# A change to a kernel

A Trainium2 kernel in raw Bass. Each change is traced through the code before it is run; then its result is given, and at the end why.

## The inputs

From the reference program:

~~~python
kernel_name = 'mk_xattn_seq_d1_seqx_r4_64a91f'
~~~

The reference program's inputs, by name, type and shape:

~~~text
x: float32 [16, 112, 320]
ctx_2048: float32 [16, 375, 512]
fside_S_0: float32 [112]
L0_xattn_W_q: float32 [320, 320]
L0_xattn_W_k: float32 [512, 320]
L0_xattn_W_v: float32 [512, 320]
L0_xattn_W_k_ip: float32 [512, 320]
L0_xattn_W_v_ip: float32 [512, 320]
L0_xattn_W_out: float32 [320, 320]
L0_xattn_b_out: float32 [320]
~~~

## The kernel

This version passes the check below. Parts that the changes do not touch are left out, as marked.

~~~python
import concourse.bass as bass
from concourse import mybir
from concourse.alu_op_type import AluOpType as ALU
from contextlib import ExitStack
F32 = mybir.dt.float32
F16 = mybir.dt.float16
ACT = mybir.ActivationFunctionType
AX = mybir.AxisListType
B, S, C = 16, 112, 320
T, E = 375, 512
NIP = 4
TX = T - NIP
H = 20
DH = C // H
P = 128
EC = E // P
CC = (C + P - 1) // P
CR = C - (CC - 1) * P
TC = T // 3
NT = 3
TROWS = [min(TC, TX - i * TC) for i in range(NT)]
NG = C // 32
HH = H // 2
VW = DH + 1 + NIP
OW = HH * 2 * VW
HALF_W = OW + HH * NIP
EPS = 1e-12
SEM_SCALE = 0.5
W_UP = 64.0
G_DOWN = 1.0 / 64.0
Q_SCALE = DH ** -0.5
NM = 10
PIECE_Q, PIECES_K, PIECES_V, PIECES_G = 0, (1, 2, 3), (4, 5, 9), (6, 7, 8)
PIECE_TURN_G = PIECES_G[-1]
TURNED_G = 160
G_DIAG = 384
NL = 4
MAKE_STEP = {2 * k: k for k in range(NM)}
NX = 4
PIECES_TEXT, PIECE_X = (0, 1, 2), 3
TURN_STEP = {1: 0, 3: 1, 5: 2, 11: 3}
NF = 4
FINISH_STEP = {13: 0, 15: 1, 17: 2, 18: 3}
VALS_STEP, POW_STEPS, EXP_STEP = 0, (3, 4, 5, 6), 10
SOFT_AT = {(2, 0): 0, (2, 1): 1, (2, 2): 2, (3, 0): 3,
           (8, 0): 4, (8, 1): 5, (8, 2): 6, (9, 0): 7, (9, 1): 8, (9, 2): 9,
           (11, 0): 10, (11, 1): 11, (11, 2): 12, (12, 0): 13}
SOFT_LATER = 1
SOFT = len(SOFT_AT)
SOFT_NORMS, SOFT_ARGS = 4, 10
TEXT_OUT_STEP = 8
K_IP_STEP, RESIDUAL_STEP = 1, 19
POW_HEADS = H // len(POW_STEPS)
AHEAD_VALS_STEP, AHEAD_NORM_STEPS, AHEAD_POW_STEPS = 14, (15, 16, 17, 18), (18, 19)
S_PAD = P
T_PAD = NT * P
def channels(j):
    return P if j < CC - 1 else CR
class Batch:
    def __init__(self, n, odd, pair):
        self.n, self.odd, self.pair = n, odd, pair
    def next(self):
        return Batch(self.n + 1, 1 - self.odd, self.pair + self.odd)
    def last(self):
        return Batch(self.n - 1, 1 - self.odd, self.pair - (1 - self.odd))
def build(nc, x, ctx, mask, w_q, w_k, w_v, w_k_ip, w_v_ip, w_out, b_out, out):
    scratch = nc.dram_tensor("v_ip_scratch", (B * NIP, C), F32, kind="Internal").ap()
    stack = ExitStack()
    with stack:
        def sb(name, shape, dt=F32):
            return stack.enter_context(nc.sbuf_tensor(name, shape, dt))
        def ps(name, shape):
            return stack.enter_context(nc.psum_tensor(name, shape, F32))
        def sem(name):
            return stack.enter_context(nc.semaphore(name))
        ident = sb("ident", [P, P])
        ident_16 = sb("ident_16", [P, P], F16)
# ... lines 78 to 112 left out
        q_hi = sb("q_hi", [P, CC, 2, S_PAD], F16)
        q_lo = sb("q_lo", [P, CC, 2, S_PAD], F16)
        k_st = [sb(f"k_st{i}", [P, NG, T], F16) for i in range(2)]
        q_st = [sb(f"q_st{i}", [P, NG, 2, S_PAD], F16) for i in range(2)]
        gram_hi = [sb(f"gram_hi{i}", [TC, NT, TX], F16) for i in range(2)]
        gram_lo = [sb(f"gram_lo{i}", [TC, NT, TX], F16) for i in range(2)]
        gram_2hi = sb("gram_2hi", [TC, 2, TX], F16)
        val = [sb(f"val{i}", [TC, NT, H, 2 * VW], F16) for i in range(2)]
        low = sb("low", [S, 4])
        prob = sb("prob", [S, 4, T])
        pT_hi = sb("pT_hi", [TC, 2, NT, S_PAD], F16)
        pT_lo = sb("pT_lo", [TC, 2, NT, S_PAD], F16)
        prob_16 = sb("prob_16", [S, 2, TX], F16)
        dual = sb("dual", [S, 2, TX])
        quad_junk = sb("quad_junk", [S, 2, TX])
        quad = [sb(f"quad{i}", [S, H]) for i in range(2)]
# ... lines 129 to 140 left out
        attn_lo = sb("attn_lo", [P, CC, S], F16)
        out_sb = sb("out_sb", [S, C])
        ps_score = [ps(f"ps_score{i}", [P, 512]) for i in range(2)]
        ps_pT = ps("ps_pT", [P, 512])
        ps_gram = [ps(f"ps_gram{i}", [P, 512]) for i in range(2)]
        ps_val = ps("ps_val", [P, 512])
        ps_prep = ps("ps_prep", [P, 512])
        ps_light = ps("ps_light", [P, 512])
# ... lines 149 to 161 left out
        s_prep, s_prep_hi, s_prep_lo, s_part_lo = sem("s_prep"), sem("s_prep_hi"), sem("s_prep_lo"), sem("s_part_lo")
        s_turn, s_turn_hi, s_turn_lo = sem("s_turn"), sem("s_turn_hi"), sem("s_turn_lo")
        s_xbias, s_kip = sem("s_xbias"), sem("s_kip")
        s_score, s_low, s_prob = sem("s_score"), sem("s_low"), sem("s_prob")
        s_pT, s_pT_hi, s_pT_lo = sem("s_pT"), sem("s_pT_hi"), sem("s_pT_lo")
        s_prob_16, s_dual = sem("s_prob_16"), sem("s_dual")
        s_gram, s_val, s_quad, s_half = sem("s_gram"), sem("s_val"), sem("s_quad"), sem("s_half")
        s_ahead = sem("s_ahead")
        s_vals, s_chain, s_soft, s_rn = sem("s_vals"), sem("s_chain"), sem("s_soft"), sem("s_rn")
        s_fin_exp, s_attn_hi = sem("s_fin_exp"), sem("s_attn_hi")
        s_text_out, s_fin, s_fin_ev = sem("s_text_out"), sem("s_fin"), sem("s_fin_ev")
        SETUP_BANKS = (ps_prep, ps_gram[0], ps_gram[1])
        TURN_BANKS = (*ps_score, ps_pT, ps_light)
        block = stack.enter_context(nc.Block())
        def reached(eng, s, value):
            if not (isinstance(value, int) and value <= 0):
                eng.wait_ge(s, value)
        def all_batches(eng, body, tail):
            pairs = B // 2
            body(Batch(0, 0, 0), True, True, False)
# ... lines 182 to 188 left out
        def load_rows(eng, dst, src, s):
            eng.dma_start(dst[:, 0:CC - 1, 0:C], src[0:(CC - 1) * P, :].rearrange("(c p) n -> p c n", p=P)).then_inc(s, 16)
            eng.dma_start(dst[0:CR, CC - 1, 0:C], src[(CC - 1) * P:C, :]).then_inc(s, 16)
# ... lines 192 to 196 left out
        def q_restack(odd, terms):
            return restack(q_st[odd], (q_hi, q_hi, q_lo, q_lo), terms)
        def k_restack(odd, terms):
            return restack(k_st[odd], (k_hi, k_lo, k_hi, k_lo), terms)
        @block.sync
        def _(sp):
            def load_ctx(a):
                sp.wait_ge(s_turn, NX * (a.n - 1) + PIECES_TEXT[-1] + 1)
                sp.dma_start(ctx_sb[:, :, :], ctx[a.n, :, :].rearrange("(c p) e -> p c e", p=TC)).then_inc(s_ctx, 16)
            def load_x(a):
                reached(sp, s_turn, NX * (a.n - 2) + PIECE_X + 1)
                reached(sp, s_xbias, a.n - 1)
                sp.dma_start(x_sb[a.odd][:, 0:C], x[a.n, :, :]).then_inc(s_x[a.odd], 16)
            def stack_kq(a, q_terms=range(4), k_terms=range(4)):
                reached(sp, s_score, H * (a.n - 1))
                sp.wait_ge(s_prep_lo, NM * a.n + PIECE_Q + 1)
                for dst, src in q_restack(a.odd, q_terms):
                    sp.dma_start(dst, src).then_inc(s_qst[a.odd], 16)
                sp.wait_ge(s_prep_lo, NM * a.n + PIECES_K[-1] + 1)
                sp.wait_ge(s_kip, a.n + 1)
                for dst, src in k_restack(a.odd, k_terms):
                    sp.dma_start(dst, src).then_inc(s_kst[a.odd], 16)
            def spread_v_ip():
                sp.wait_ge(s_setup_ev, 4)
                sp.dma_start(scratch[:, :], vip_rows[:, :]).then_inc(s_vip_out, 16)
                sp.wait_ge(s_vip_out, 16)
                sp.wait_ge(s_pool_set, 1)
                vip_view = scratch.rearrange("(n b) c -> n b c", n=NIP)
                for h in range(H):
                    sp.dma_start(vip_diag[h * NIP:(h + 1) * NIP, :, h * DH:(h + 1) * DH],
                                 vip_view[:, :, h * DH:(h + 1) * DH]).then_inc(s_vip_in, 16)
# ... lines 228 to 237 left out
            load_context_weight(sp, 3)
            sp.dma_start(bias_sb[:, :], b_out.partition_broadcast(S)).then_inc(s_small, 16)
            sp.dma_start(mask_sb[:, :], mask.rearrange("(s a) -> s a", a=1)).then_inc(s_small, 16)
            sp.wait_ge(s_const, 3)
            stack_kq(Batch(0, 0, 0), (0, 1), (0, 1, 2))
            load_rows(sp, wo_sb, w_out, s_wo)
            def body(b, prepare, turning, finishing):
                if turning:
                    load_ctx(b.next().next())
                    load_x(b.next().next())
                if isinstance(b.n, int) and b.n == 0:
                    spread_v_ip()
                if prepare:
                    stack_kq(b.next())
            all_batches(sp, body, lambda b: None)
        @block.gpsimd
        def _(pool):
            for x_ in x_sb:
# ... lines 256 to 265 left out
            nc.gpsimd.affine_select(out=head_rows[:, :, :], in_=head_rows[:, :, :], compare_op=ALU.is_ge, fill=0.0,
                                    base=0, pattern=[[-DH, 2], [-2 * DH, 4]], channel_multiplier=1).then_inc(s_fill, 1)
            pool.wait_ge(s_fill, 2)
            nc.gpsimd.affine_select(out=head_rows[:, :, :], in_=head_rows[:, :, :], compare_op=ALU.is_ge, fill=0.0,
                                    base=DH - 1, pattern=[[DH, 2], [2 * DH, 4]], channel_multiplier=-1).then_inc(s_const, 1)
            for t_ in (*text_hi, *text_lo):
                nc.gpsimd.memset(t_[:, :, T:T_PAD], 0.0)
            for t_ in (q_hi, q_lo, pT_hi, pT_lo):
                nc.gpsimd.memset(t_[:, :, :, S:S_PAD], 0.0)
            for t_ in (kip_hi, kip_lo):
                nc.gpsimd.memset(t_[:, CC - 1, :, :], 0.0)
            nc.gpsimd.memset(ident_16[:, :], 0.0).then_inc(s_fill, 1)
            pool.wait_ge(s_fill, 3)
            nc.gpsimd.affine_select(out=ident_16[:, :], in_=ident_16[:, :], compare_op=ALU.not_equal, fill=1.0,
                                    base=0, pattern=[[-1, P]], channel_multiplier=1).then_inc(s_const, 1)
            nc.gpsimd.memset(minus_half[:, :], -0.5)
            nc.gpsimd.memset(ones[:, :], 1.0)
            nc.gpsimd.memset(attn[:, C:CC * P], 0.0)
            nc.gpsimd.memset(prob[:, :, TX:T], 0.0)
            for v in val:
                nc.gpsimd.memset(v[:, :, :, DH:DH + 1], 1.0)
                nc.gpsimd.memset(v[:, :, :, VW + DH:VW + DH + 1], 0.0)
            nc.gpsimd.memset(vip_diag[:, :, :], 0.0).then_inc(s_pool_set, 1)
            def residual(a):
                pool.wait_ge(s_x[a.odd], 16 * (a.pair + 1))
                reached(pool, s_fin_ev, NF * (a.n - 1))
                nc.gpsimd.tensor_tensor(x_bias[a.odd][:, :], x_sb[a.odd][:, 0:C], bias_sb[:, :], ALU.add).then_inc(s_xbias, 1)
            def batch_k_ip(a):
                reached(pool, s_kst[1 - a.odd], 256 * (a.last().pair + 1))
# ... lines 295 to 298 left out
            batch_k_ip(Batch(0, 0, 0))
            pool.wait_ge(s_ipsq, 1)
            pool.wait_ge(s_pool_set, 1)
            nc.gpsimd.tensor_tensor(ip_norm[:, 2:3], ip_norm[:, 1:2], minus_half[0:B * NIP, 0:1], ALU.pow).then_inc(s_pool_set, 1)
            pool.wait_ge(s_small, 32)
            residual(Batch(0, 0, 0))
            def duals(b, h):
                g = H * b.n + h
                pool.wait_ge(s_prob_16, g + 1)
                reached(pool, s_quad, g - 1)
                nc.gpsimd.tensor_tensor(dual[:, h % 2, :], prob[:, h % 4, 0:TX], prob_16[:, h % 2, :], ALU.subtract).then_inc(s_dual, 1)
            def sum_values(f, half):
                pool.wait_ge(s_half, 2 * f.n + half + 1)
                o = half_sb[f.odd][:, half, 0:OW].rearrange("s (h w) -> s h w", w=2 * VW)
                return nc.gpsimd.tensor_tensor(vals[:, half * HH:(half + 1) * HH, :], o[:, :, 0:VW], o[:, :, VW:2 * VW], ALU.add)
# ... lines 314 to 333 left out
            def body(b, prepare, turning, finishing):
                for h in range(H):
                    if h + 1 < H:
                        duals(b, h + 1)
                    elif prepare:
                        duals(b.next(), 0)
                    if finishing:
                        end(b.last(), h)
                    if not prepare and h == AHEAD_VALS_STEP:
                        pool.wait_ge(s_text_out, b.n)
                        pool.wait_ge(s_soft, SOFT * (b.n - 1) + SOFT_ARGS)
                        sum_values(b, 0).then_inc(s_ahead, 1)
                    if not prepare and h in AHEAD_POW_STEPS:
                        pool.wait_ge(s_ahead, 1 + SOFT_NORMS)
                        inverse_roots(AHEAD_POW_STEPS.index(h))
                    if prepare and h == K_IP_STEP:
                        batch_k_ip(b.next())
                    if prepare and h == RESIDUAL_STEP:
                        residual(b.next())
# ... lines 353 to 357 left out
        def _(pe):
            def split3(dst, parts_l, parts_r, chunks):
                n, total = 0, 3 * chunks
                for c in range(chunks):
                    for a, b_ in ((0, 0), (0, 1), (1, 0)):
                        last = nc.tensor.matmul(dst, parts_l(a, c), parts_r(b_, c), start=(n == 0), stop=(n == total - 1))
                        n += 1
                return last
# ... lines 366 to 385 left out
            def make(a, k, banks=(ps_prep,)):
# ... lines 387 to 413 left out
                                      lambda h_, c: (x_hi, x_lo)[h_][0:channels(c), c, :], CC)
                elif k in PIECES_G:
                    i = k - PIECES_G[0]
                    m, n0 = TROWS[i], i * TC
                    hi, lo = text
                    if k == PIECE_TURN_G:
                        g, blocks = gram_hi[a.odd], bank[:, TURNED_G:G_DIAG].bitcast(F16)
                        for n, (r0, c0) in enumerate(((0, 1), (0, 2), (1, 2))):
                            nc.tensor.transpose(blocks[0:TROWS[c0], n * P:n * P + TC], g[:, r0, c0 * TC:c0 * TC + TROWS[c0]], ident_16[0:TC, 0:TC])
                    for e in range(EC):
                        nc.tensor.matmul(bank[:, G_DIAG:G_DIAG + m], hi[:, e, n0:n0 + P], lo[:, e, n0:n0 + m],
                                         start=(e == 0), stop=(e == EC - 1))
# ... lines 426 to 428 left out
                                                    start=(e == 0 and part == 0), stop=(e == EC - 1 and part == 2), skip_group_check=True)
                else:
                    i = PIECES_V.index(k)
                    m, n0 = TROWS[i], i * TC
                    last = split3(bank[:, 0:C], lambda h_, e: text[h_][:, e, n0:n0 + P],
                                  lambda h_, e: w[h_][:, e, 1, :], EC)
                last.then_inc(s_prep, 1)
            def scores(b, h):
                g = H * b.n + h
                if h == 0:
                    pe.wait_ge(s_kst[b.odd], 256 * (b.pair + 1))
                    pe.wait_ge(s_qst[b.odd], 256 * (b.pair + 1))
                reached(pe, s_prob, g - 1)
                nc.tensor.matmul(ps_score[h % 2][:, 0:TX], q_st[b.odd][:, h // 2, h % 2, :], k_st[b.odd][:, h // 2, 0:TX],
                                 start=True, stop=True).then_inc(s_score, 1)
            def transposes(b, h):
                g = H * b.n + h
                pe.wait_ge(s_prob, g + 1)
                reached(pe, s_pT_lo, g)
                for i in range(NT):
                    last = nc.tensor.transpose(ps_pT[0:TC, i * S:(i + 1) * S], prob[:, h % 4, i * TC:(i + 1) * TC],
                                               ident[0:S, 0:S])
                last.then_inc(s_pT, 1)
            def products(b, h):
                g = H * b.n + h
                if h == 0:
                    pe.wait_ge(s_prep_lo, NM * (b.n + 1))
                pe.wait_ge(s_pT_lo, g + 1)
                reached(pe, s_quad, g - 1)
                gh, gl, v = gram_hi[b.odd], gram_lo[b.odd], val[b.odd]
                hh = h % HH
                o = hh * 2 * VW
                def gram_part(i):
                    hi = pT_hi[0:TROWS[i], h % 2, i, :]
                    nc.tensor.matmul(ps_gram[h % 2][:, 0:TX], hi, gh[0:TROWS[i], i, :], start=(i == 0), stop=False, skip_group_check=True)
                    last = nc.tensor.matmul(ps_gram[h % 2][:, i * TC:TX], hi, gl[0:TROWS[i], i, i * TC:TX], start=False,
                                            stop=(i == NT - 1), skip_group_check=True)
                    if i == NT - 1:
                        last.then_inc(s_gram, 1)
                def val_part(i):
                    r = TROWS[i]
                    nc.tensor.matmul(ps_val[:, o:o + 2 * VW], pT_hi[0:r, h % 2, i, :], v[0:r, i, h, :], start=(i == 0), stop=False,
                                     skip_group_check=True)
                    nc.tensor.matmul(ps_val[:, o:o + VW], pT_lo[0:r, h % 2, i, :], v[0:r, i, h, 0:VW], start=False,
                                     stop=(i == NT - 1), skip_group_check=True)
                if hh == 0:
                    for i in range(NT):
                        gram_part(i)
                    reached(pe, s_half, 2 * b.n + h // HH)
                    for i in range(NT):
                        val_part(i)
                else:
                    for i in range(NT):
                        gram_part(i)
                        val_part(i)
                nc.tensor.matmul(ps_val[:, OW + hh * NIP:OW + (hh + 1) * NIP], q_st[b.odd][:, h // 2, h % 2, :],
                                 k_st[b.odd][:, h // 2, TX:T], start=True, stop=True, skip_group_check=True).then_inc(s_val, 1)
# ... lines 486 to 536 left out
            light_bank_free(2 * NX, 0)
            nc.tensor.matmul(ps_light[0:S, 0:64], ones[:, :], ip_diag[:, :], start=True, stop=True).then_inc(s_setup_pe, 1)
            scores(start, 0)
            scores(start, 1)
            make(start, NM - 1, SETUP_BANKS)
            transposes(start, 0)
            scores(start, 2)
            pe.wait_ge(s_prep_lo, NM)
            pe.wait_ge(s_setup_ev, 5)
            def body(b, prepare, turning, finishing):
                turned, finished = (NX * (b.n + 2) if turning else NX * B), (NF * (b.n - 1) if finishing else 0)
                for h in range(H):
                    if h + 3 < H:
                        scores(b, h + 3)
                    elif prepare:
                        scores(b.next(), h + 3 - H)
                    if h + 1 < H:
                        transposes(b, h + 1)
                    elif prepare:
                        transposes(b.next(), 0)
                    products(b, h)
                    if prepare and h in MAKE_STEP:
                        make(b.next(), MAKE_STEP[h])
                    if turning and h in TURN_STEP:
                        light_bank_free(turned, finished)
                        turn(b.next().next(), TURN_STEP[h])
                        turned = turned + 1
                    if finishing and h in FINISH_STEP:
                        light_bank_free(turned, finished)
                        finish(b.last(), FINISH_STEP[h])
                        finished = finished + 1
# ... lines 568 to 573 left out
        def _(act):
# ... lines 575 to 584 left out
            def make_hi(a, k, banks=(ps_prep,)):
                bank = banks[k % len(banks)]
                act.wait_ge(s_prep, NM * a.n + k + 1)
                if k in PIECES_K:
                    j = k - PIECES_K[0]
                    if j == 0:
                        reached(act, s_kst[1 - a.odd], 256 * (a.last().pair + 1))
                    m = channels(j)
                    last = nc.scalar.activation(k_hi[0:m, j, 0:TX], bank[0:m, 0:TX], ACT.Copy, scale=1.0 / W_UP)
                elif k == PIECE_Q:
                    reached(act, s_qst[1 - a.odd], 256 * (a.last().pair + 1))
                    for e in range(2):
                        last = nc.scalar.activation(q_hi[:, :, e, 0:S], bank[:, 0:CC * S].rearrange("p (c s) -> p c s", s=S),
                                                    ACT.Copy, scale=q_mask[:, e:e + 1])
                elif k in PIECES_G:
                    i = k - PIECES_G[0]
                    m, n0 = TROWS[i], i * TC
                    if k == PIECE_TURN_G:
                        nc.scalar.activation(gram_hi[a.odd][:, 1, 0:TC], bank[0:TC, TURNED_G:G_DIAG].bitcast(F16)[:, 0:TC], ACT.Copy)
                    nc.scalar.activation(gram_hi[a.odd][0:m, i, n0:TX], bank[0:m, 0:TX - n0], ACT.Copy, scale=G_DOWN)
                    if i < NT - 1:
                        nc.scalar.activation(gram_2hi[0:m, i, n0 + m:TX], bank[0:m, m:TX - n0], ACT.Copy, scale=2 * G_DOWN)
                    last = nc.scalar.activation(val[a.odd][0:m, i, :, DH + 1:VW],
                                                bank[0:m, TX - n0:T - n0].unsqueeze(1).to_broadcast([m, H, NIP]), ACT.Copy, scale=G_DOWN)
                else:
                    i = PIECES_V.index(k)
                    m = TROWS[i]
                    if i == 0:
                        reached(act, s_val, H * (a.n - 1))
                    last = nc.scalar.activation(val[a.odd][0:m, i, :, 0:DH], bank[0:m, 0:C].rearrange("p (h d) -> p h d", d=DH),
                                                ACT.Copy, scale=1.0 / W_UP)
                last.then_inc(s_prep_hi, 1)
            def exps(b, h):
                g = H * b.n + h
                act.wait_ge(s_low, g + 1)
                reached(act, s_dual, g - 3)
                nc.scalar.activation(prob[:, h % 4, 0:TX], ps_score[h % 2][0:S, 0:TX], ACT.Exp, bias=low[:, h % 4:h % 4 + 1],
                                     scale=-1.0).then_inc(s_prob, 1)
            def probs_hi(b, h):
                g = H * b.n + h
                act.wait_ge(s_pT, g + 1)
                reached(act, s_val, g - 1)
                nc.scalar.activation(pT_hi[:, h % 2, :, 0:S], ps_pT[0:TC, 0:NT * S].rearrange("p (c s) -> p c s", s=S), ACT.Copy).then_inc(s_pT_hi, 1)
            def halve(b, h):
                g = H * b.n + h
                act.wait_ge(s_prob, g + 1)
                reached(act, s_dual, g - 1)
                nc.scalar.activation(prob_16[:, h % 2, :], prob[:, h % 4, 0:TX], ACT.Copy, scale=0.5).then_inc(s_prob_16, 1)
            def half_out(b, half):
                act.wait_ge(s_val, H * b.n + (half + 1) * HH)
                if half == 0:
                    reached(act, s_text_out, b.n - 1)
                    reached(act, s_soft, SOFT * (b.n - 2) + SOFT_ARGS)
                nc.scalar.activation(half_sb[b.odd][:, half, :], ps_val[0:S, 0:HALF_W], ACT.Copy).then_inc(s_half, 1)
            def fin_exp(f):
                act.wait_ge(s_soft, SOFT * f.n + SOFT_ARGS)
                reached(act, s_soft, SOFT * f.n)
                nc.scalar.activation(fexp[:, :, :], fused[:, :, :], ACT.Exp).then_inc(s_fin_exp, 1)
# ... lines 643 to 652 left out
            def split_weight(hi, raw, s, loads):
                act.wait_ge(s, 16 * loads)
                nc.scalar.activation(hi, raw, ACT.Copy, scale=W_UP).then_inc(s_wsplit_hi, 1)
# ... lines 656 to 669 left out
            exps(start, 1)
            make_hi(start, NM - 1, SETUP_BANKS)
            probs_hi(start, 0)
            halve(start, 0)
            exps(start, 2)
            split_weight(wo_hi[:, :, :], wo_sb[:, :, :], s_wo, 2)
            def body(b, prepare, turning, finishing):
                for h in range(H):
                    if h + 1 < H:
                        probs_hi(b, h + 1)
                    elif prepare:
                        probs_hi(b.next(), 0)
                    if prepare and h - 1 in MAKE_STEP:
                        make_hi(b.next(), MAKE_STEP[h - 1])
                    if turning and h - 1 in TURN_STEP:
                        turn_hi(b.next().next(), TURN_STEP[h - 1])
                    if finishing and FINISH_STEP.get(h - 1) == 2:
                        attn_out(b.last())
                    if h + 3 < H:
                        exps(b, h + 3)
                    elif prepare:
                        exps(b.next(), h + 3 - H)
                    if h % HH == HH - 1:
                        half_out(b, h // HH)
                    if h + 1 < H:
                        halve(b, h + 1)
                    elif prepare:
                        halve(b.next(), 0)
                    if finishing and h == EXP_STEP + (0 if prepare else SOFT_LATER):
                        fin_exp(b.last())
                    if finishing and h == H - 1:
                        store(b.last())
# ... lines 702 to 708 left out
        def _(dve):
            def low_part(out_, psum, scale, hi):
                return nc.vector.scalar_tensor_tensor(out=out_, in0=psum, scalar=scale, in1=hi, op0=ALU.mult, op1=ALU.subtract)
            def add_part(io, psum, scale):
                return nc.vector.scalar_tensor_tensor(out=io, in0=psum, scalar=scale, in1=io, op0=ALU.mult, op1=ALU.add)
# ... lines 714 to 724 left out
            def make_lo(a, k, banks=(ps_prep,)):
# ... lines 726 to 741 left out
                                        q_mask[:, e:e + 1], q_hi[:, :, e, 0:S])
                elif k in PIECES_G:
                    i = k - PIECES_G[0]
                    m, n0 = TROWS[i], i * TC
                    g, gl, v = gram_hi[a.odd], gram_lo[a.odd], val[a.odd]
                    low_part(gl[0:m, i, n0:n0 + m], bank[0:m, 0:m], G_DOWN, g[0:m, i, n0:n0 + m]).then_inc(s_part_lo, 1)
                    if i < NT - 1:
                        low_part(gl[0:m, i, n0 + m:TX], bank[0:m, m:TX - n0], 2 * G_DOWN, gram_2hi[0:m, i, n0 + m:TX])
                    low_part(v[0:m, i, :, VW + DH + 1:2 * VW],
                             bank[0:m, TX - n0:T - n0].unsqueeze(1).to_broadcast([m, H, NIP]), G_DOWN, v[0:m, i, :, DH + 1:VW])
                    if k == PIECE_TURN_G:
                        nc.vector.tensor_copy(g[0:m, 2, 0:2 * TC].rearrange("p (i t) -> p i t", t=TC),
                                              bank[0:m, TURNED_G:G_DIAG].bitcast(F16)[:, P:3 * P].rearrange("p (i t) -> p i t", t=P)[:, :, 0:TC])
                    dve.wait_ge(s_part_lo, NL * a.n + 2 + i)
                    last = add_part(gl[0:m, i, n0:n0 + m], bank[0:m, G_DIAG:G_DIAG + m], 2 * G_DOWN)
                else:
# ... lines 758 to 764 left out
            def minimum(b, h):
                g = H * b.n + h
                dve.wait_ge(s_score, g + 1)
                reached(dve, s_prob, g - 3)
                nc.vector.tensor_reduce(low[:, h % 4:h % 4 + 1], ps_score[h % 2][0:S, 0:TX], AX.X, ALU.min).then_inc(s_low, 1)
            def probs_lo(b, h):
                g = H * b.n + h
                dve.wait_ge(s_pT_hi, g + 1)
                nc.vector.tensor_tensor(pT_lo[:, h % 2, :, 0:S], ps_pT[0:TC, 0:NT * S].rearrange("p (c s) -> p c s", s=S),
                                        pT_hi[:, h % 2, :, 0:S], ALU.subtract).then_inc(s_pT_lo, 1)
            def quadratic(b, h):
                g = H * b.n + h
                dve.wait_ge(s_gram, g + 1)
                dve.wait_ge(s_dual, g + 1)
                nc.vector.tensor_tensor_reduce(out=quad_junk[:, h % 2, :], in0=ps_gram[h % 2][0:S, 0:TX], in1=dual[:, h % 2, :], scale=1.0,
                                               scalar=0.0, op0=ALU.mult, op1=ALU.add,
                                               accum_out=quad[b.odd][:, h:h + 1]).then_inc(s_quad, 1)
            def norms(f, k, h0, h1):
# ... lines 783 to 786 left out
                    return nc.vector.tensor_tensor(n[:, 0, :], quad[f.odd][:, h0:h1], r, ALU.mult)
                if k == 2:
                    return nc.vector.tensor_tensor(n[:, 1, :], n[:, 0, :], r, ALU.mult)
                return nc.vector.tensor_scalar(n[:, 2, :], n[:, 1, :], 2.0 / G_DOWN, EPS * EPS, ALU.mult, ALU.max)
            def norms_ahead(f, k):
                dve.wait_ge(s_ahead, k + 1)
                if k == 0:
                    dve.wait_ge(s_quad, H * f.n + HH)
                    dve.wait_ge(s_text_out, f.n)
                norms(f, k, 0, HH).then_inc(s_ahead, 1)
            def soft(f, k, ahead=False):
                def over_ip(v):
                    return v.unsqueeze(2).to_broadcast([S, H, NIP])
# ... lines 800 to 859 left out
            def split_weight(n, lo, raw, hi):
                dve.wait_ge(s_wsplit_hi, n + 1)
                low_part(lo, raw, W_UP, hi).then_inc(s_wsplit_lo, 1)
# ... lines 863 to 903 left out
            dve.wait_ge(s_setup_pe, 3)
            nc.vector.tensor_copy(vip_rows[:, :], ps_val[0:64, 0:C]).then_inc(s_setup_ev, 1)
            dve.wait_ge(s_setup_pe, 4)
            nc.vector.tensor_copy(ip_inv[:, :, :].rearrange("s n b -> s (n b)"), ps_light[0:S, 0:64]).then_inc(s_setup_ev, 1)
            minimum(start, 0)
            minimum(start, 1)
            make_lo(start, NM - 1, SETUP_BANKS)
            probs_lo(start, 0)
            minimum(start, 2)
            split_weight(3, wo_lo[:, :, :], wo_sb[:, :, :], wo_hi[:, :, :])
            dve.wait_ge(s_small, 32)
            def body(b, prepare, turning, finishing):
                later = 0 if prepare else SOFT_LATER
                def softly(h, place):
                    if finishing and (h - later, place) in SOFT_AT:
                        soft(b.last(), SOFT_AT[h - later, place])
                for h in range(H):
                    if h + 3 < H:
                        minimum(b, h + 3)
                    elif prepare:
                        minimum(b.next(), h + 3 - H)
                    softly(h, 0)
                    if h + 1 < H:
                        probs_lo(b, h + 1)
                    elif prepare:
                        probs_lo(b.next(), 0)
                    if prepare and h - 1 in MAKE_STEP:
                        make_lo(b.next(), MAKE_STEP[h - 1])
                    if turning and h - 1 in TURN_STEP:
                        turn_lo(b.next().next(), TURN_STEP[h - 1])
                    if finishing and h - 1 in FINISH_STEP:
                        finish(b.last(), FINISH_STEP[h - 1])
                    softly(h, 1)
                    quadratic(b, h)
                    softly(h, 2)
                    if not prepare and h in AHEAD_NORM_STEPS:
                        norms_ahead(b, AHEAD_NORM_STEPS.index(h))
            def tail(b):
# ... lines 942 to 946 left out
_INS = ['x', 'ctx_2048', 'fside_S_0', 'L0_xattn_W_q', 'L0_xattn_W_k', 'L0_xattn_W_v', 'L0_xattn_W_k_ip', 'L0_xattn_W_v_ip',
        'L0_xattn_W_out', 'L0_xattn_b_out']
def kernel(**inputs):
# ... lines 950 to 954 left out
    for name in _INS:
        a = np.ascontiguousarray(inputs[name])
        arrays[f"in_{name}"] = a
        args.append(nc.dram_tensor(f"in_{name}", a.shape, mybir.dt.from_np(a.dtype), kind="ExternalInput").ap())
    args.append(nc.dram_tensor("out_0", (B, S, C), F32, kind="ExternalOutput").ap())
# ... lines 960 to 963 left out
~~~

## The check

Each version is built for the chip and then run in the instruction-level simulator with its race detector on. The run must end, and the outputs must be finite and agree with the reference within bounds. A version can fail by a data race, a semaphore race, a deadlock, NaN or inf, wrong values, a read of memory that it has not written, or a refusal by the build. The simulator fills memory that was never written with NaN and refuses most reads of bytes that still belong to an earlier tile. The race detector takes semaphore waits and drains, with what follows from them, as order. Queue order serves between TensorE's matmuls and transposes, except in the row-tile case below; on another engine it does not order a compute instruction's write after an earlier compute instruction's read, whatever the distance. It also counts as data races, when nothing orders them, two engines on one PSUM bank and 32-partition quadrant, reads included; two matmuls from different row tiles of one tiling mode into one bank and quadrant; and two Pool instructions in which different Q7 cores both read or both write the same 16 partitions, the cores being counted from each operand's start partition. A wait on an engine's compute instruction covers its earlier compute instructions. Most reads of SBUF or PSUM bytes last written under another tensor's name are refused, padding included.

## Change 1, to the kernel above

~~~diff
--- before.py
+++ after.py
@@ -18,7 +18,8 @@
 CR = C - (CC - 1) * P
 TC = T // 3
 NT = 3
-TROWS = [min(TC, TX - i * TC) for i in range(NT)]
+TB = P
+TROWS = [min(TB, TX - i * TB) for i in range(NT)]
 NG = C // 32
 HH = H // 2
 VW = DH + 1 + NIP
@@ -54,6 +55,8 @@
 AHEAD_VALS_STEP, AHEAD_NORM_STEPS, AHEAD_POW_STEPS = 14, (15, 16, 17, 18), (18, 19)
 S_PAD = P
 T_PAD = NT * P
+PT_SLOTS = 4
+K_STACK_STEP, Q_STACK_STEP = 9, 3
 def channels(j):
     return P if j < CC - 1 else CR
 class Batch:
@@ -114,15 +117,14 @@
         q_lo = sb("q_lo", [P, CC, 2, S_PAD], F16)
         k_st = [sb(f"k_st{i}", [P, NG, T], F16) for i in range(2)]
         q_st = [sb(f"q_st{i}", [P, NG, 2, S_PAD], F16) for i in range(2)]
-        gram_hi = [sb(f"gram_hi{i}", [TC, NT, TX], F16) for i in range(2)]
-        gram_lo = [sb(f"gram_lo{i}", [TC, NT, TX], F16) for i in range(2)]
-        gram_2hi = sb("gram_2hi", [TC, 2, TX], F16)
-        val = [sb(f"val{i}", [TC, NT, H, 2 * VW], F16) for i in range(2)]
+        gram_hi = [sb(f"gram_hi{i}", [P, NT, TX], F16) for i in range(2)]
+        gram_lo = [sb(f"gram_lo{i}", [P, NT, TX], F16) for i in range(2)]
+        gram_2hi = sb("gram_2hi", [P, 2, TX], F16)
+        val = [sb(f"val{i}", [P, NT, H, 2 * VW], F16) for i in range(2)]
         low = sb("low", [S, 4])
         prob = sb("prob", [S, 4, T])
-        pT_hi = sb("pT_hi", [TC, 2, NT, S_PAD], F16)
-        pT_lo = sb("pT_lo", [TC, 2, NT, S_PAD], F16)
-        prob_16 = sb("prob_16", [S, 2, TX], F16)
+        prob_16 = sb("prob_16", [S, PT_SLOTS, 2, T_PAD], F16)
+        pT = sb("pT", [P, PT_SLOTS, 2 * NT, S_PAD], F16)
         dual = sb("dual", [S, 2, TX])
         quad_junk = sb("quad_junk", [S, 2, TX])
         quad = [sb(f"quad{i}", [S, H]) for i in range(2)]
@@ -141,7 +143,7 @@
         attn_lo = sb("attn_lo", [P, CC, S], F16)
         out_sb = sb("out_sb", [S, C])
         ps_score = [ps(f"ps_score{i}", [P, 512]) for i in range(2)]
-        ps_pT = ps("ps_pT", [P, 512])
+        ps_turn = ps("ps_turn", [P, 512])
         ps_gram = [ps(f"ps_gram{i}", [P, 512]) for i in range(2)]
         ps_val = ps("ps_val", [P, 512])
         ps_prep = ps("ps_prep", [P, 512])
@@ -163,15 +165,15 @@
         s_turn, s_turn_hi, s_turn_lo = sem("s_turn"), sem("s_turn_hi"), sem("s_turn_lo")
         s_xbias, s_kip = sem("s_xbias"), sem("s_kip")
         s_score, s_low, s_prob = sem("s_score"), sem("s_low"), sem("s_prob")
-        s_pT, s_pT_hi, s_pT_lo = sem("s_pT"), sem("s_pT_hi"), sem("s_pT_lo")
-        s_prob_16, s_dual = sem("s_prob_16"), sem("s_dual")
+        s_pT = [sem(f"s_pT{i}") for i in range(PT_SLOTS)]
+        s_prob_hi, s_prob_lo, s_dual = sem("s_prob_hi"), sem("s_prob_lo"), sem("s_dual")
         s_gram, s_val, s_quad, s_half = sem("s_gram"), sem("s_val"), sem("s_quad"), sem("s_half")
         s_ahead = sem("s_ahead")
         s_vals, s_chain, s_soft, s_rn = sem("s_vals"), sem("s_chain"), sem("s_soft"), sem("s_rn")
         s_fin_exp, s_attn_hi = sem("s_fin_exp"), sem("s_attn_hi")
         s_text_out, s_fin, s_fin_ev = sem("s_text_out"), sem("s_fin"), sem("s_fin_ev")
         SETUP_BANKS = (ps_prep, ps_gram[0], ps_gram[1])
-        TURN_BANKS = (*ps_score, ps_pT, ps_light)
+        TURN_BANKS = (*ps_score, ps_turn, ps_light)
         block = stack.enter_context(nc.Block())
         def reached(eng, s, value):
             if not (isinstance(value, int) and value <= 0):
@@ -207,15 +209,25 @@
                 reached(sp, s_turn, NX * (a.n - 2) + PIECE_X + 1)
                 reached(sp, s_xbias, a.n - 1)
                 sp.dma_start(x_sb[a.odd][:, 0:C], x[a.n, :, :]).then_inc(s_x[a.odd], 16)
-            def stack_kq(a, q_terms=range(4), k_terms=range(4)):
-                reached(sp, s_score, H * (a.n - 1))
-                sp.wait_ge(s_prep_lo, NM * a.n + PIECE_Q + 1)
-                for dst, src in q_restack(a.odd, q_terms):
+            def stack_q(a, n0=0, n1=16, terms=range(4)):
+                if n0 == 0:
+                    reached(sp, s_score, H * (a.n - 1))
+                    sp.wait_ge(s_prep_lo, NM * a.n + PIECE_Q + 1)
+                for dst, src in q_restack(a.odd, terms)[n0:n1]:
                     sp.dma_start(dst, src).then_inc(s_qst[a.odd], 16)
-                sp.wait_ge(s_prep_lo, NM * a.n + PIECES_K[-1] + 1)
-                sp.wait_ge(s_kip, a.n + 1)
-                for dst, src in k_restack(a.odd, k_terms):
+            def stack_k(a, n0=0, n1=16, terms=range(4)):
+                if n0 == 0:
+                    reached(sp, s_score, H * (a.n - 1))
+                    sp.wait_ge(s_prep_lo, NM * a.n + PIECES_K[-1] + 1)
+                    sp.wait_ge(s_kip, a.n + 1)
+                for dst, src in k_restack(a.odd, terms)[n0:n1]:
                     sp.dma_start(dst, src).then_inc(s_kst[a.odd], 16)
+            def turn_probs(b, h):
+                g = H * b.n + h
+                sp.wait_ge(s_prob_lo, g + 1)
+                reached(sp, s_val, g + 1 - PT_SLOTS)
+                sp.dma_start_transpose(pT[:, h % PT_SLOTS, :, 0:S],
+                                       prob_16[:, h % PT_SLOTS, :, :].rearrange("s a t -> s (a t)")).then_inc(s_pT[h % PT_SLOTS], 16)
             def spread_v_ip():
                 sp.wait_ge(s_setup_ev, 4)
                 sp.dma_start(scratch[:, :], vip_rows[:, :]).then_inc(s_vip_out, 16)
@@ -239,17 +251,28 @@
             sp.dma_start(bias_sb[:, :], b_out.partition_broadcast(S)).then_inc(s_small, 16)
             sp.dma_start(mask_sb[:, :], mask.rearrange("(s a) -> s a", a=1)).then_inc(s_small, 16)
             sp.wait_ge(s_const, 3)
-            stack_kq(Batch(0, 0, 0), (0, 1), (0, 1, 2))
+            stack_q(Batch(0, 0, 0), terms=(0, 1))
+            stack_k(Batch(0, 0, 0), terms=(0, 1, 2))
             load_rows(sp, wo_sb, w_out, s_wo)
+            for h in range(3):
+                turn_probs(Batch(0, 0, 0), h)
             def body(b, prepare, turning, finishing):
-                if turning:
-                    load_ctx(b.next().next())
-                    load_x(b.next().next())
-                if isinstance(b.n, int) and b.n == 0:
-                    spread_v_ip()
-                if prepare:
-                    stack_kq(b.next())
-            all_batches(sp, body, lambda b: None)
+                for h in range(H):
+                    if turning and h == 0:
+                        load_ctx(b.next().next())
+                        load_x(b.next().next())
+                    if h == 1 and isinstance(b.n, int) and b.n == 0:
+                        spread_v_ip()
+                    if prepare and Q_STACK_STEP <= h < Q_STACK_STEP + 4:
+                        stack_q(b.next(), 4 * (h - Q_STACK_STEP), 4 * (h - Q_STACK_STEP + 1))
+                    if prepare and K_STACK_STEP <= h < K_STACK_STEP + 4:
+                        stack_k(b.next(), 4 * (h - K_STACK_STEP), 4 * (h - K_STACK_STEP + 1))
+                    if h + 3 < H:
+                        turn_probs(b, h + 3)
+                    elif prepare:
+                        turn_probs(b.next(), h + 3 - H)
+            for n in range(B):
+                body(Batch(n, n % 2, n // 2), n < B - 1, n < B - 2, n > 0)
         @block.gpsimd
         def _(pool):
             for x_ in x_sb:
@@ -270,7 +293,7 @@
                                     base=DH - 1, pattern=[[DH, 2], [2 * DH, 4]], channel_multiplier=-1).then_inc(s_const, 1)
             for t_ in (*text_hi, *text_lo):
                 nc.gpsimd.memset(t_[:, :, T:T_PAD], 0.0)
-            for t_ in (q_hi, q_lo, pT_hi, pT_lo):
+            for t_ in (q_hi, q_lo, pT):
                 nc.gpsimd.memset(t_[:, :, :, S:S_PAD], 0.0)
             for t_ in (kip_hi, kip_lo):
                 nc.gpsimd.memset(t_[:, CC - 1, :, :], 0.0)
@@ -282,6 +305,7 @@
             nc.gpsimd.memset(ones[:, :], 1.0)
             nc.gpsimd.memset(attn[:, C:CC * P], 0.0)
             nc.gpsimd.memset(prob[:, :, TX:T], 0.0)
+            nc.gpsimd.memset(prob_16[:, :, :, TX:T_PAD], 0.0)
             for v in val:
                 nc.gpsimd.memset(v[:, :, :, DH:DH + 1], 1.0)
                 nc.gpsimd.memset(v[:, :, :, VW + DH:VW + DH + 1], 0.0)
@@ -304,9 +328,9 @@
             residual(Batch(0, 0, 0))
             def duals(b, h):
                 g = H * b.n + h
-                pool.wait_ge(s_prob_16, g + 1)
+                pool.wait_ge(s_prob_lo, g + 1)
                 reached(pool, s_quad, g - 1)
-                nc.gpsimd.tensor_tensor(dual[:, h % 2, :], prob[:, h % 4, 0:TX], prob_16[:, h % 2, :], ALU.subtract).then_inc(s_dual, 1)
+                nc.gpsimd.tensor_tensor(dual[:, h % 2, :], prob[:, h % 4, 0:TX], prob_16[:, h % PT_SLOTS, 1, 0:TX], ALU.add).then_inc(s_dual, 1)
             def sum_values(f, half):
                 pool.wait_ge(s_half, 2 * f.n + half + 1)
                 o = half_sb[f.odd][:, half, 0:OW].rearrange("s (h w) -> s h w", w=2 * VW)
@@ -414,12 +438,12 @@
                                       lambda h_, c: (x_hi, x_lo)[h_][0:channels(c), c, :], CC)
                 elif k in PIECES_G:
                     i = k - PIECES_G[0]
-                    m, n0 = TROWS[i], i * TC
+                    m, n0 = TROWS[i], i * TB
                     hi, lo = text
                     if k == PIECE_TURN_G:
                         g, blocks = gram_hi[a.odd], bank[:, TURNED_G:G_DIAG].bitcast(F16)
                         for n, (r0, c0) in enumerate(((0, 1), (0, 2), (1, 2))):
-                            nc.tensor.transpose(blocks[0:TROWS[c0], n * P:n * P + TC], g[:, r0, c0 * TC:c0 * TC + TROWS[c0]], ident_16[0:TC, 0:TC])
+                            nc.tensor.transpose(blocks[0:TROWS[c0], n * P:(n + 1) * P], g[:, r0, c0 * TB:c0 * TB + TROWS[c0]], ident_16[:, :])
                     for e in range(EC):
                         nc.tensor.matmul(bank[:, G_DIAG:G_DIAG + m], hi[:, e, n0:n0 + P], lo[:, e, n0:n0 + m],
                                          start=(e == 0), stop=(e == EC - 1))
@@ -429,7 +453,7 @@
                                                     start=(e == 0 and part == 0), stop=(e == EC - 1 and part == 2), skip_group_check=True)
                 else:
                     i = PIECES_V.index(k)
-                    m, n0 = TROWS[i], i * TC
+                    m, n0 = TROWS[i], i * TB
                     last = split3(bank[:, 0:C], lambda h_, e: text[h_][:, e, n0:n0 + P],
                                   lambda h_, e: w[h_][:, e, 1, :], EC)
                 last.then_inc(s_prep, 1)
@@ -441,35 +465,27 @@
                 reached(pe, s_prob, g - 1)
                 nc.tensor.matmul(ps_score[h % 2][:, 0:TX], q_st[b.odd][:, h // 2, h % 2, :], k_st[b.odd][:, h // 2, 0:TX],
                                  start=True, stop=True).then_inc(s_score, 1)
-            def transposes(b, h):
-                g = H * b.n + h
-                pe.wait_ge(s_prob, g + 1)
-                reached(pe, s_pT_lo, g)
-                for i in range(NT):
-                    last = nc.tensor.transpose(ps_pT[0:TC, i * S:(i + 1) * S], prob[:, h % 4, i * TC:(i + 1) * TC],
-                                               ident[0:S, 0:S])
-                last.then_inc(s_pT, 1)
             def products(b, h):
                 g = H * b.n + h
                 if h == 0:
                     pe.wait_ge(s_prep_lo, NM * (b.n + 1))
-                pe.wait_ge(s_pT_lo, g + 1)
+                pe.wait_ge(s_pT[h % PT_SLOTS], 16 * (H // PT_SLOTS * b.n + h // PT_SLOTS + 1))
                 reached(pe, s_quad, g - 1)
                 gh, gl, v = gram_hi[b.odd], gram_lo[b.odd], val[b.odd]
                 hh = h % HH
                 o = hh * 2 * VW
                 def gram_part(i):
-                    hi = pT_hi[0:TROWS[i], h % 2, i, :]
+                    hi = pT[0:TROWS[i], h % PT_SLOTS, i, :]
                     nc.tensor.matmul(ps_gram[h % 2][:, 0:TX], hi, gh[0:TROWS[i], i, :], start=(i == 0), stop=False, skip_group_check=True)
-                    last = nc.tensor.matmul(ps_gram[h % 2][:, i * TC:TX], hi, gl[0:TROWS[i], i, i * TC:TX], start=False,
+                    last = nc.tensor.matmul(ps_gram[h % 2][:, i * TB:TX], hi, gl[0:TROWS[i], i, i * TB:TX], start=False,
                                             stop=(i == NT - 1), skip_group_check=True)
                     if i == NT - 1:
                         last.then_inc(s_gram, 1)
                 def val_part(i):
                     r = TROWS[i]
-                    nc.tensor.matmul(ps_val[:, o:o + 2 * VW], pT_hi[0:r, h % 2, i, :], v[0:r, i, h, :], start=(i == 0), stop=False,
+                    nc.tensor.matmul(ps_val[:, o:o + 2 * VW], pT[0:r, h % PT_SLOTS, i, :], v[0:r, i, h, :], start=(i == 0), stop=False,
                                      skip_group_check=True)
-                    nc.tensor.matmul(ps_val[:, o:o + VW], pT_lo[0:r, h % 2, i, :], v[0:r, i, h, 0:VW], start=False,
+                    nc.tensor.matmul(ps_val[:, o:o + VW], pT[0:r, h % PT_SLOTS, NT + i, :], v[0:r, i, h, 0:VW], start=False,
                                      stop=(i == NT - 1), skip_group_check=True)
                 if hh == 0:
                     for i in range(NT):
@@ -539,7 +555,6 @@
             scores(start, 0)
             scores(start, 1)
             make(start, NM - 1, SETUP_BANKS)
-            transposes(start, 0)
             scores(start, 2)
             pe.wait_ge(s_prep_lo, NM)
             pe.wait_ge(s_setup_ev, 5)
@@ -550,10 +565,6 @@
                         scores(b, h + 3)
                     elif prepare:
                         scores(b.next(), h + 3 - H)
-                    if h + 1 < H:
-                        transposes(b, h + 1)
-                    elif prepare:
-                        transposes(b.next(), 0)
                     products(b, h)
                     if prepare and h in MAKE_STEP:
                         make(b.next(), MAKE_STEP[h])
@@ -598,9 +609,9 @@
                                                     ACT.Copy, scale=q_mask[:, e:e + 1])
                 elif k in PIECES_G:
                     i = k - PIECES_G[0]
-                    m, n0 = TROWS[i], i * TC
+                    m, n0 = TROWS[i], i * TB
                     if k == PIECE_TURN_G:
-                        nc.scalar.activation(gram_hi[a.odd][:, 1, 0:TC], bank[0:TC, TURNED_G:G_DIAG].bitcast(F16)[:, 0:TC], ACT.Copy)
+                        nc.scalar.activation(gram_hi[a.odd][:, 1, 0:TB], bank[:, TURNED_G:G_DIAG].bitcast(F16)[:, 0:TB], ACT.Copy)
                     nc.scalar.activation(gram_hi[a.odd][0:m, i, n0:TX], bank[0:m, 0:TX - n0], ACT.Copy, scale=G_DOWN)
                     if i < NT - 1:
                         nc.scalar.activation(gram_2hi[0:m, i, n0 + m:TX], bank[0:m, m:TX - n0], ACT.Copy, scale=2 * G_DOWN)
@@ -622,14 +633,9 @@
                                      scale=-1.0).then_inc(s_prob, 1)
             def probs_hi(b, h):
                 g = H * b.n + h
-                act.wait_ge(s_pT, g + 1)
-                reached(act, s_val, g - 1)
-                nc.scalar.activation(pT_hi[:, h % 2, :, 0:S], ps_pT[0:TC, 0:NT * S].rearrange("p (c s) -> p c s", s=S), ACT.Copy).then_inc(s_pT_hi, 1)
-            def halve(b, h):
-                g = H * b.n + h
                 act.wait_ge(s_prob, g + 1)
-                reached(act, s_dual, g - 1)
-                nc.scalar.activation(prob_16[:, h % 2, :], prob[:, h % 4, 0:TX], ACT.Copy, scale=0.5).then_inc(s_prob_16, 1)
+                reached(act, s_pT[h % PT_SLOTS], 16 * (H // PT_SLOTS * b.n + h // PT_SLOTS))
+                nc.scalar.activation(prob_16[:, h % PT_SLOTS, 0, 0:TX], prob[:, h % 4, 0:TX], ACT.Copy).then_inc(s_prob_hi, 1)
             def half_out(b, half):
                 act.wait_ge(s_val, H * b.n + (half + 1) * HH)
                 if half == 0:
@@ -670,15 +676,12 @@
             exps(start, 1)
             make_hi(start, NM - 1, SETUP_BANKS)
             probs_hi(start, 0)
-            halve(start, 0)
+            probs_hi(start, 1)
             exps(start, 2)
+            probs_hi(start, 2)
             split_weight(wo_hi[:, :, :], wo_sb[:, :, :], s_wo, 2)
             def body(b, prepare, turning, finishing):
                 for h in range(H):
-                    if h + 1 < H:
-                        probs_hi(b, h + 1)
-                    elif prepare:
-                        probs_hi(b.next(), 0)
                     if prepare and h - 1 in MAKE_STEP:
                         make_hi(b.next(), MAKE_STEP[h - 1])
                     if turning and h - 1 in TURN_STEP:
@@ -689,12 +692,12 @@
                         exps(b, h + 3)
                     elif prepare:
                         exps(b.next(), h + 3 - H)
+                    if h + 3 < H:
+                        probs_hi(b, h + 3)
+                    elif prepare:
+                        probs_hi(b.next(), h + 3 - H)
                     if h % HH == HH - 1:
                         half_out(b, h // HH)
-                    if h + 1 < H:
-                        halve(b, h + 1)
-                    elif prepare:
-                        halve(b.next(), 0)
                     if finishing and h == EXP_STEP + (0 if prepare else SOFT_LATER):
                         fin_exp(b.last())
                     if finishing and h == H - 1:
@@ -742,7 +745,7 @@
                                         q_mask[:, e:e + 1], q_hi[:, :, e, 0:S])
                 elif k in PIECES_G:
                     i = k - PIECES_G[0]
-                    m, n0 = TROWS[i], i * TC
+                    m, n0 = TROWS[i], i * TB
                     g, gl, v = gram_hi[a.odd], gram_lo[a.odd], val[a.odd]
                     low_part(gl[0:m, i, n0:n0 + m], bank[0:m, 0:m], G_DOWN, g[0:m, i, n0:n0 + m]).then_inc(s_part_lo, 1)
                     if i < NT - 1:
@@ -750,8 +753,7 @@
                     low_part(v[0:m, i, :, VW + DH + 1:2 * VW],
                              bank[0:m, TX - n0:T - n0].unsqueeze(1).to_broadcast([m, H, NIP]), G_DOWN, v[0:m, i, :, DH + 1:VW])
                     if k == PIECE_TURN_G:
-                        nc.vector.tensor_copy(g[0:m, 2, 0:2 * TC].rearrange("p (i t) -> p i t", t=TC),
-                                              bank[0:m, TURNED_G:G_DIAG].bitcast(F16)[:, P:3 * P].rearrange("p (i t) -> p i t", t=P)[:, :, 0:TC])
+                        nc.vector.tensor_copy(g[0:m, 2, 0:2 * TB], bank[0:m, TURNED_G:G_DIAG].bitcast(F16)[:, P:3 * P])
                     dve.wait_ge(s_part_lo, NL * a.n + 2 + i)
                     last = add_part(gl[0:m, i, n0:n0 + m], bank[0:m, G_DIAG:G_DIAG + m], 2 * G_DOWN)
                 else:
@@ -769,9 +771,9 @@
                 nc.vector.tensor_reduce(low[:, h % 4:h % 4 + 1], ps_score[h % 2][0:S, 0:TX], AX.X, ALU.min).then_inc(s_low, 1)
             def probs_lo(b, h):
                 g = H * b.n + h
-                dve.wait_ge(s_pT_hi, g + 1)
-                nc.vector.tensor_tensor(pT_lo[:, h % 2, :, 0:S], ps_pT[0:TC, 0:NT * S].rearrange("p (c s) -> p c s", s=S),
-                                        pT_hi[:, h % 2, :, 0:S], ALU.subtract).then_inc(s_pT_lo, 1)
+                dve.wait_ge(s_prob_hi, g + 1)
+                nc.vector.tensor_tensor(prob_16[:, h % PT_SLOTS, 1, 0:TX], prob[:, h % 4, 0:TX], prob_16[:, h % PT_SLOTS, 0, 0:TX],
+                                        ALU.subtract).then_inc(s_prob_lo, 1)
             def quadratic(b, h):
                 g = H * b.n + h
                 dve.wait_ge(s_gram, g + 1)
@@ -787,7 +789,7 @@
                     return nc.vector.tensor_tensor(n[:, 0, :], quad[f.odd][:, h0:h1], r, ALU.mult)
                 if k == 2:
                     return nc.vector.tensor_tensor(n[:, 1, :], n[:, 0, :], r, ALU.mult)
-                return nc.vector.tensor_scalar(n[:, 2, :], n[:, 1, :], 2.0 / G_DOWN, EPS * EPS, ALU.mult, ALU.max)
+                return nc.vector.tensor_scalar(n[:, 2, :], n[:, 1, :], 1.0 / G_DOWN, EPS * EPS, ALU.mult, ALU.max)
             def norms_ahead(f, k):
                 dve.wait_ge(s_ahead, k + 1)
                 if k == 0:
@@ -909,7 +911,9 @@
             minimum(start, 1)
             make_lo(start, NM - 1, SETUP_BANKS)
             probs_lo(start, 0)
+            probs_lo(start, 1)
             minimum(start, 2)
+            probs_lo(start, 2)
             split_weight(3, wo_lo[:, :, :], wo_sb[:, :, :], wo_hi[:, :, :])
             dve.wait_ge(s_small, 32)
             def body(b, prepare, turning, finishing):
@@ -923,10 +927,6 @@
                     elif prepare:
                         minimum(b.next(), h + 3 - H)
                     softly(h, 0)
-                    if h + 1 < H:
-                        probs_lo(b, h + 1)
-                    elif prepare:
-                        probs_lo(b.next(), 0)
                     if prepare and h - 1 in MAKE_STEP:
                         make_lo(b.next(), MAKE_STEP[h - 1])
                     if turning and h - 1 in TURN_STEP:
@@ -935,6 +935,10 @@
                         finish(b.last(), FINISH_STEP[h - 1])
                     softly(h, 1)
                     quadratic(b, h)
+                    if h + 3 < H:
+                        probs_lo(b, h + 3)
+                    elif prepare:
+                        probs_lo(b.next(), h + 3 - H)
                     softly(h, 2)
                     if not prepare and h in AHEAD_NORM_STEPS:
                         norms_ahead(b, AHEAD_NORM_STEPS.index(h))
~~~

### Trace

1. The hunks, in order.
   - Constants: `TB = P`, so TROWS = [128, 128, 115] (was 125, 125, 121). `PT_SLOTS = 4`, `K_STACK_STEP, Q_STACK_STEP = 9, 3`.
   - SBUF: gram_hi/lo, gram_2hi and val go to 128 partitions; prob_16 becomes [S,4,2,384] fp16; pT [128,4,6,128] replaces pT_hi and pT_lo.
   - PSUM: ps_pT becomes ps_turn. Semaphores: four s_pT, plus s_prob_hi and s_prob_lo.
   - SP: stack_q and stack_k in slices, turn_probs, an unrolled loop, spread_v_ip at h == 1.
   - Pool: memset of the prob_16 pad; duals adds the low plane.
   - PE: `transposes` removed; products read pT; text blocks step by TB.
   - ACT: probs_hi writes prob_16 plane 0; halve removed.
   - DVE: probs_lo writes plane 1, after quadratic; norm scale 1/G_DOWN.

2. Text tiling. Does a block leave its tensor or bank? n0 = 0, 128, 256. The stationary slice n0:n0+P ends at 384 = T_PAD, and T:T_PAD is zeroed. For i=0 the main columns are 0:375 and the diagonal 384:512, exactly the end of the bank. For i=2 the main columns are 0:119, below TURNED_G = 160. 160:384 is 224 fp32 words, 448 fp16, and the three transposes take 384. No overlap.

3. Turned blocks. n=0 writes 128x128, n=1 and n=2 write 115x128. Their sources, g[:,0,128:256], g[:,0,256:371] and g[:,1,256:371], lie in columns that make_hi wrote for i=0 and i=1 on all 128 rows. ACT reads 128 rows of block 0, all written; DVE reads [0:115, 128:384], all written. gram_hi block 1 then has 0:128 from the turn and 128:371 direct; block 2 has 0:256 and 256:371. gl is read from i*TB on, where low_part wrote. A last-block contraction of 115 rows covers 256..370. Complete.

4. The DMA transpose. Input is prob_16[:, slot] as [112, 768], output [128, 6, 112]. The Trainium skill's DMA page asks for a HWDGE issuer, SBUF destination, 2-byte dtype, partitions a multiple of 16 and 32-byte alignment. SP issues, the dtype is fp16, 112 = 7*16, slots step 1536 bytes and rows 256 bytes. Block j, row p is column j*128+p: blocks 0..2 are the high plane, 3..5 the low plane, which is what `i` and `NT + i` read. The printed transposes are all on SP, so no second transposing stream is seen.

5. Are all source bytes written? Columns 371:384 of both planes come from the new Pool memset, which stands after the s_const increments. SP's first turn_probs follows `sp.wait_ge(s_kip, a.n + 1)`. batch_k_ip is called by Pool after the memsets; its increment is in left-out lines, but s_kip is Pool's by that call. A wait on it covers the memsets. The pT pad 112:128 is zeroed even earlier and reaches PE through SP's chain.

6. Slot reuse of pT. Head g waits `s_val >= g-3`, so products(g-4), ending in the s_val matmul, are done. g=3 needs no wait; g=4 waits 1; g=319 waits 316. PE's wait on slot h%4 is 16*(5n + h//4 + 1): n=0,h=0 gives 16; n=7,h=9 gives 608; n=15,h=19 gives 1280. Five uses per slot and batch agree. Could two DMAs in flight share one s_pT? The second needs s_val g+1, which PE gives only after waiting on the first. One at a time.

7. prob_16 hazards. probs_hi(g) waits for the same slot's previous transpose, which itself waited for s_prob_lo, so DVE's read of plane 0 is past. probs_lo(g) overwrites plane 1, read by DMA g-4 (covered through s_prob_hi) and by Pool's duals(g-4). The latter: exps(g) waits `s_dual >= g-3`, and probs_hi(g) waits on exps(g). Closed transitively.

8. prob reuse. exps(g) overwrites prob slot g%4, read by probs_hi(g-4) on ACT itself, where queue order would not serve. s_dual g-3 implies s_prob_lo g-3, which implies s_prob_hi g-3. All three readers are covered despite the lost PE reader and halve.

9. Arithmetic. Formerly hi·G·(p - hi/2)·2 = hi·G·(hi + 2lo). Now dual = p + lo = hi + 2lo, with scale 1/G_DOWN. Equal.

10. Setup progress. ACT: exps 1, make_hi 9, probs_hi 0 and 1, exps 2, probs_hi 2. DVE: minimum 0 and 1, make_lo 9, probs_lo 0 and 1, minimum 2, probs_lo 2. PE's scores 2 needs s_prob 1. load_rows for wo precedes turn_probs, so the wo split is not blocked. spread_v_ip now stands behind turn_probs(0,3), which needs DVE step 0 of the body. vip_rows itself appears only at the printed end of setup, and nothing printed between there and the bodies waits on s_vip_in.

11. SP blocking in the body. At h=3 it waits for piece 0, made at PE step 0 and finished by DVE at step 1; turn_probs up to head 5 is already issued. At h=9 it waits for piece 3, made at step 6, finished at DVE step 7; heads up to 11 are issued. K stacking ends at h=12, before PE's scores(next,0) at step 17. load_x at body n, h=0 waits s_xbias n+1, from Pool at body n-1, h=19, which needs finish steps of that body and DVE step 19, not head 3 of batch n. No cycle.

12. ACT and DVE cycles. probs_lo(h+3) follows quadratic(h); that needs dual(h) and gram(h), whose transpose was fed by probs_lo(h) three steps before. half_out at h=9 waits for products(9), which needs quadratic(7). It drains.

13. Stack reuse. products also read q_st and k_st of batch a-2; piece Q of batch a is made after products(a-1,0), so s_prep_lo covers them. Each restack in the body counts 16 DMAs = 256. The slice `[n0:n1]` needs restack to return a list; its body is left out and not guessed.

14. Unrolled SP. Flags n<15, n<14, n>0. all_batches is partly left out; B=16 with absolute semaphore values gives the same counts. Removed s_pT_hi, s_pT_lo and s_prob_16 have no printed waiter left.

15. Space. prob_16 grows 4660 bytes and pT 3072, so 7732 per partition; the total cannot be formed.

16. Weighing. No printed line fails. The riskiest new access is probs_lo's overwrite of plane 1 under Pool's read, closed by `reached(act, s_dual, g - 3)` in exps. What remains is the builder's view of the 3-D transpose output and of space. The forecast is a pass.

Verdict before the run: it passes the check (chance of passing: 80 in 100).

### Result

The version passed the check. It also gave the right result on a Trainium2 chip.

## Why change 1 passed

A near version failed with a semaphore race:

~~~text
SemaphoreRace: PE (I-2642) waits for semaphore $145 s_pT >= 16, which can be met by SP (I-96) (incremented it to 16) and also by SP (I-100) (incremented it to 48): on hardware the wait may pass after either.
~~~

From that version to this one:

~~~diff
--- before.py
+++ after.py
@@ -166,5 +166,5 @@
         s_xbias, s_kip = sem("s_xbias"), sem("s_kip")
         s_score, s_low, s_prob = sem("s_score"), sem("s_low"), sem("s_prob")
-        s_pT = sem("s_pT")
+        s_pT = [sem(f"s_pT{i}") for i in range(PT_SLOTS)]
         s_prob_hi, s_prob_lo, s_dual = sem("s_prob_hi"), sem("s_prob_lo"), sem("s_dual")
         s_gram, s_val, s_quad, s_half = sem("s_gram"), sem("s_val"), sem("s_quad"), sem("s_half")
@@ -228,5 +228,5 @@
                 reached(sp, s_val, g + 1 - PT_SLOTS)
                 sp.dma_start_transpose(pT[:, h % PT_SLOTS, :, 0:S],
-                                       prob_16[:, h % PT_SLOTS, :, :].rearrange("s a t -> s (a t)")).then_inc(s_pT, 16)
+                                       prob_16[:, h % PT_SLOTS, :, :].rearrange("s a t -> s (a t)")).then_inc(s_pT[h % PT_SLOTS], 16)
             def spread_v_ip():
                 sp.wait_ge(s_setup_ev, 4)
@@ -470,5 +470,5 @@
                 if h == 0:
                     pe.wait_ge(s_prep_lo, NM * (b.n + 1))
-                pe.wait_ge(s_pT, 16 * (g + 1))
+                pe.wait_ge(s_pT[h % PT_SLOTS], 16 * (H // PT_SLOTS * b.n + h // PT_SLOTS + 1))
                 reached(pe, s_quad, g - 1)
                 gh, gl, v = gram_hi[b.odd], gram_lo[b.odd], val[b.odd]
@@ -635,5 +635,5 @@
                 g = H * b.n + h
                 act.wait_ge(s_prob, g + 1)
-                reached(act, s_pT, 16 * (g + 1 - PT_SLOTS))
+                reached(act, s_pT[h % PT_SLOTS], 16 * (H // PT_SLOTS * b.n + h // PT_SLOTS))
                 nc.scalar.activation(prob_16[:, h % PT_SLOTS, 0, 0:TX], prob[:, h % 4, 0:TX], ACT.Copy).then_inc(s_prob_hi, 1)
             def half_out(b, half):
~~~

The version holds because each prob_16/pT slot has its own completion semaphore. `for h in range(3): turn_probs(...)` issues three transposing DMAs, and heads 0 to 3 get no `s_val` wait, so several can be in flight.

In the near version all of them added to one `s_pT`. PE's `pe.wait_ge(s_pT, 16 * (g + 1))` asked for 16 at head 0. The message says that SP (I-96) meets this wait, and also SP (I-100), which raised the count to 48. I-100 is likely head 2's DMA.

The message says that the wait may pass after either DMA. The Trainium skill's DMA page gives the reason: a DMA runs on up to 16 engines that finish independently, and increments from a later DMA can fill an earlier one's count. PE could then read pT before it had landed; for this kernel on the chip, not run.

Now head g adds only to `s_pT[h % PT_SLOTS]`. The slot's next DMA first passes `reached(sp, s_val, g + 1 - PT_SLOTS)`. That count comes from the last matmul of products(g-4), issued after PE's wait on the same slot.

ACT's wait is closed too: DMA g needs `s_prob_lo` g+1, hence `s_prob_hi` g+1, which follows that wait. H = 20 gives five uses per slot and batch, so `H // PT_SLOTS * b.n` is exact.

The trace in hindsight. The forecast was right. Step 6 decided it: it asked whether two DMAs could share one s_pT and closed that through s_val and PE's earlier wait. It did not name ACT's wait on the same semaphore; steps 7 and 8 supply most of that chain. The recounts stand: waits of 16, 608 and 1280, and growth of 4660 + 3072 = 7732 bytes. Step 5 rests on the unseen s_kip increment, step 13 on restack's unseen body, step 14 on all_batches. The pass settles that the build takes the 3-D transpose output, the slicing of the restack result and the space. The chip run shows right values there as well.

To carry over. When DMAs that may be in flight together feed a rotating buffer, check that each slot has its own semaphore and that the slot's next DMA is ordered, for every wait on its previous count, after that wait or after the increments that the wait counted.
